# A change to a kernel

A Trainium2 kernel in raw Bass. Each change is traced through the code before it is run; then its result is given, and at the end why.

## The inputs

From the reference program:

~~~python
kernel_name = 'mk_decoder_preln_d2_seqx_r4_165c09'
~~~

The reference program's inputs, by name, type and shape:

~~~text
x: float32 [16, 128, 256]
ctx_1024: float32 [16, 128, 256]
itok_Bx1xSx1_0_63: int32 [16, 1, 128, 1]
mask_BxSxS2_bf0: bool [16, 128, 128]
L0_attn_qk: float32 [256, 256]
L0_attn_ov: float32 [256, 256]
L0_xattn_Wq: float32 [256, 256]
L0_xattn_bq: float32 [256]
L0_xattn_Wk: float32 [256, 256]
L0_xattn_bk: float32 [256]
L0_xattn_Wv: float32 [256, 256]
L0_xattn_bv: float32 [256]
L0_ffn_w_router: float32 [256, 16]
L0_ffn_b_router: float32 [16]
L0_ffn_w1: float32 [1024, 256]
L0_ffn_b1: float32 [1024]
L0_ffn_w2: float32 [256, 1024]
L0_ffn_b2: float32 [256]
L1_attn_w_qkv: float32 [768, 256]
L1_attn_b_qkv: float32 [768]
L1_attn_w_o: float32 [256, 256]
L1_attn_b_o: float32 [256]
L1_xattn_ln_q_w: float32 [256]
L1_xattn_ln_q_b: float32 [256]
L1_xattn_w_q: float32 [256, 256]
L1_xattn_b_q: float32 [256]
L1_xattn_ln_k_w: float32 [256]
L1_xattn_ln_k_b: float32 [256]
L1_xattn_w_k: float32 [256, 256]
L1_xattn_b_k: float32 [256]
L1_xattn_ln_v_w: float32 [256]
L1_xattn_ln_v_b: float32 [256]
L1_xattn_w_v: float32 [256, 256]
L1_xattn_b_v: float32 [256]
L1_xattn_ln_o_w: float32 [256]
L1_xattn_ln_o_b: float32 [256]
L1_xattn_w_o: float32 [256, 256]
L1_xattn_b_o: float32 [256]
L1_ffn_gate_weight: float32 [8, 256]
L1_ffn_w_gate: float32 [8, 128, 256]
L1_ffn_w_up: float32 [8, 128, 256]
L1_ffn_w_down: float32 [8, 256, 128]
L1_ffn_ws_gate: float32 [256, 256]
L1_ffn_ws_up: float32 [256, 256]
L1_ffn_ws_down: float32 [256, 256]
~~~

## The kernel

This version passes the check below. Parts that the changes do not touch are left out, as marked.

~~~python
from contextlib import ExitStack
import numpy as np
import concourse.bass as bass
from concourse import mybir
P = 128
F32 = mybir.dt.float32
BF16 = mybir.dt.bfloat16
F16 = mybir.dt.float16
U8 = mybir.dt.uint8
I32 = mybir.dt.int32
ALU = mybir.AluOpType
ACT = mybir.ActivationFunctionType
AX = mybir.AxisListType
B, S, D = 16, 128, 256
C = D // P
H, DH = 16, 16
PAIRS = B // 2
T = 2 * S
NB, BLOCK, TOPB = 16, 64, 4
FF = NB * BLOCK // P
# ... lines 21 to 45 left out
def program(nc, x, ctxT, ctx, tokq, tokk, mask, maskT, ident, causal, causalT, vec, rows, lnb, before, blank,
# ... lines 47 to 49 left out
    with stack:
# ... lines 51 to 94 left out
        xnT = [sb(f"xnT{r}", [P, C, T]) for r in range(3)]
# ... lines 96 to 99 left out
        drained = {n: sem(f"drained_{n}") for n in names}
# ... lines 101 to 105 left out
        mxT = [sb(f"mxT{r}", [H, S]) for r in two]
        pr = [sb(f"pr{r}", [P, 4, S]) for r in range(4)]
        oT = [sb(f"oT{r}", [P, 4, S]) for r in two]
# ... lines 109 to 129 left out
        hT = [sb(f"hT{r}", [P, FF, T]) for r in two]
        seen = hT[1][:].rearrange("p a b -> p (a b)").bitcast(BF16)[:, 0:B * S].rearrange("p (b s) -> p b s", b=B)
        hidden = hT[1][:].rearrange("p a b -> p (a b)").bitcast(BF16)[:, B * S:2 * B * S].rearrange("p (b s) -> p b s", b=B)
        maskT8 = hT[1][:].rearrange("p a b -> p (a b)").bitcast(U8)[:, 4 * B * S // 2:3 * B * S].rearrange("p (b s) -> p b s", b=B)
        tk = hT[0][:].rearrange("p a b -> p (a b)").bitcast(I32).rearrange("p (b s) -> p b s", b=B)
        parts = [hT[i // 2][:].rearrange("p a b -> p (a b)")[:, (i % 2) * 1024:(i % 2 + 1) * 1024]
# ... lines 136 to 146 left out
        xtT = [t[:].rearrange("p c t -> p (c t)")[:, 0:D] for t in xnT]
        flat = [t[:].rearrange("p a s -> p (a s)") for t in oT]
# ... lines 149 to 151 left out
        yt = [pr[r][:].rearrange("p a s -> p (a s)")[:, 0:D] for r in range(4)]
        flat = [qM[r // 2][:, r % 2].rearrange("p i t -> p (i t)") for r in range(4)]
        flat += [va[r // 2][:, r % 2].rearrange("p h d -> p (h d)") for r in range(4)]
        flat += [hT[r // 4][:].rearrange("p a b -> p (a b)")[:, (r % 4) * 2 * D:(r % 4 + 1) * 2 * D] for r in range(8)]
# ... lines 156 to 168 left out
        flat = [t[:].rearrange("p a s -> p (a s)") for t in pr + oT] + [t[:].rearrange("p j d -> p (j d)") for t in hd]
# ... lines 170 to 189 left out
        flat = pr[0][:].rearrange("p a s -> p (a s)")
        over_step = flat[:, 0:E * (REGION // P)].rearrange("p (e m) -> p e m", e=E)
        over_upto = flat[:, E * (REGION // P):E * (REGION // P) + E * E].rearrange("p (a e) -> p a e", a=E)
        flat = [t[:].rearrange("p a s -> p (a s)")[:, 0:TILES * (E - 1)].rearrange("p (t e) -> p t e", e=E - 1) for t in pr[1:3]]
# ... lines 194 to 209 left out
        ri_done, warmed, clipped, masked_done, s_causT, s_maskT, s_seen = sems(
            "ri_done warmed clipped masked_done s_causT s_maskT s_seen")
# ... lines 212 to 239 left out
        UNITS = 5 * PAIRS + 1
        ATT = {1: 0, 3: 1, 4: 2}
        def stage(U):
            return U // PAIRS if 0 <= U < UNITS else None
# ... lines 244 to 247 left out
        def attends(U):
            return stage(U) in ATT
        def shifted(U):
            return attends(U)
        def masked(U, n):
            before = sum(len(DVE_MASKED[masking(V)]) for V in range(PAIRS, U) if attends(V))
# ... lines 254 to 260 left out
        def earlier(U, j):
            return (U, 0) if j else (U - 1, 1)
        def following(U, j):
            return (U + 1, 0) if j else (U, 1)
# ... lines 265 to 271 left out
        def full(*what):
            b, n = spot[what]
            return filled[b], n
        def emptied(*what):
            b, n = spot[what]
            return drained[b], n
        def xp(p):
            return X[:, 2 * p:2 * p + 2, :]
        def xs(p, j):
            return X[:, 2 * p + j, :]
        def over(ap, n):
            return ap.unsqueeze(1).to_broadcast([P, n, ap.shape[1]])
        def along(ap, n):
            return ap.unsqueeze(2).to_broadcast([P, ap.shape[1], n])
        def four(b):
            return bank[b][:, :].rearrange("p (a s) -> p a s", a=4)
        def twice(b):
# ... lines 289 to 294 stand in the diff
        def _(pe):
            mm, tr = nc.tensor.matmul, nc.tensor.transpose
            def turn_pair(b, src):
                for c in range(C):
                    for j in two:
                        o = c * T + j * S
                        last = tr(bank[b][:, o:o + S], src[:, j, c * P:(c + 1) * P], idn[:])
                last.then_inc(filled[b], 1)
            def across(b, w, moving, col=0):
                for o in range(C):
                    for c in range(C):
                        last = mm(bank[b][:, o * T:(o + 1) * T], w[:, c, col + o * P:col + (o + 1) * P],
                                  moving[:, c, :], start=c == 0, stop=c == C - 1)
                last.then_inc(filled[b], 1)
            def along_tokens(b, still, w, n=D, col=0):
                for j in two:
                    for c in range(C):
# ... lines 312 to 314 left out
            def turn_x(W):
                b, n = begin("pj", "xT", W)
                pe.wait_ge(drained[b], n - 1)
                if stage(W) == 4:
                    pe.wait_ge(*emptied("o", W - PAIRS))
                    turn_pair(b, xp(W % PAIRS))
                else:
                    pe.wait_ge(xn_done, normed(W))
                    turn_pair(b, xn[W % 4])
            def query0(W):
                b, n = begin("pj", "q", W)
                pe.wait_ge(drained[b], n - 1)
                pe.wait_ge(*emptied("xT", W))
                across(b, Wqk, xnT[W % 3])
            def scores0(U):
# ... lines 330 to 332 left out
                for j in two:
                    s = slice(j * S, (j + 1) * S)
                    for c in range(C):
                        last = mm(bank[b][:, s], qT[U % 2][:, c, s], xnT[U % 3][:, c, s],
# ... lines 337 to 360 left out
            def preload(b, masks, p, j):
                mm(bank[b][:, :], idnb[:], masks[:, 2 * p + j:2 * p + j + 1, :].to_broadcast([P, 4, S]),
                   start=True, stop=False, skip_group_check=True)
            def by_query(U, j):
# ... lines 365 to 378 left out
                for c in range(C):
                    for i in two:
                        for b, strip, added in sides:
                            o = (2 * c + i) * S
                            last = mm(bank[b][:, o:o + S], qM[U % 2][strip, c, i, s], kM[U % 2][strip, c, i, s],
                                      start=not added, stop=True, skip_group_check=True)
                            if (c, i) == (C - 1, 1):
                                last.then_inc(filled[b], 1)
            def turn_maxima(U, j):
                b, n = begin("pj" if (U, j) == (3 * PAIRS, 0) else "ov", "mT", U, j)
                pe.wait_ge(drained[b], n - 1)
                pe.wait_ge(*emptied("n", U, 4 * j + 3))
                tr(bank[b][0:H, 0:S], mx[j][:], idn[:]).then_inc(filled[b], 1)
            def by_key(U, j):
                f, p = U // PAIRS, U % PAIRS
                masks = {1: None, 3: None, 4: mbT1}[f]
                sides = []
                for n in range(4 * j, 4 * j + 4):
                    b, k = begin("sc", "s", U, n)
                    pe.wait_ge(drained[b], k - 1)
                    added = masks is not None and n not in DVE_MASKED[masking(U)]
                    if added:
                        preload(b, masks, p, j)
                    sides.append((b, slice(32 * (n % 4), 32 * (n % 4) + 32), added))
                pe.wait_ge(s_shift[j], 32 * (att(U) + 1))
                s = slice(j * S, (j + 1) * S)
                for c in range(C):
                    for i in two:
                        for b, strip, added in sides:
                            o = (2 * c + i) * S
                            last = mm(bank[b][:, o:o + S], kM[U % 2][strip, c, i, s], qM[U % 2][strip, c, i, s],
                                      start=not added, stop=True, skip_group_check=True)
                            if (c, i) == (C - 1, 1):
                                last.then_inc(filled[b], 1)
            def count_hidden(i):
                b, n = begin("pj", "hidden", i)
                pe.wait_ge(drained[b], n - 1)
                if i == 0:
                    pe.wait_ge(s_seen, 1)
                    pe.wait_ge(s_counts, 1)
                mm(bank[b][:, :], onesb[:], seen[:, 4 * i:4 * i + 4, :], start=True, stop=True).then_inc(filled[b], 1)
            def probs_times_values(U, j):
                b, k = begin("ov", "O", U, j)
                pe.wait_ge(drained[b], k - 1)
                pe.wait_ge(*emptied("v", U))
                for g in range(4):
                    if U // PAIRS == 1 and g < 2:
                        pe.wait_ge(clipped, 4 * att(U) + 2 * j + g + 1)
                    else:
# ... lines 428 to 434 stand in the diff
                pe.wait_ge(drained[b], n - 1)
                pe.wait_ge(*emptied("O", U, j))
                for g in range(4):
                    last = tr(bank[b][:, g * S:(g + 1) * S], oT[j][:, g, :], idn[:])
                last.then_inc(filled[b], 1)
            def key1(W):
                b, n = begin("pj", "k", W)
                pe.wait_ge(drained[b], n - 1)
                pe.wait_ge(s_ct[W % 2], 16 * (W % PAIRS // 2 + 1))
                across(b, Wk0, cT[W % 2])
            def query1(W):
                b, n = begin("pj", "q", W)
                pe.wait_ge(drained[b], n - 1)
                pe.wait_ge(*emptied("xT", W))
                across(b, Wq0, xnT[W % 3])
            def value1(W):
# ... lines 451 to 453 left out
            def router(W):
                b, n = begin("pj", "r", W)
                pe.wait_ge(drained[b], n - 1)
                pe.wait_ge(*emptied("xT", W))
                along_tokens(b, xnT[W % 3], Wr0, NB)
# ... lines 459 to 465 left out
            def up2(U, c):
                b, n = begin("sc", "h", U, c)
                pe.wait_ge(drained[b], n - 1)
                if c == 0:
                    pe.wait_ge(*emptied("xT", U))
                for d in range(C):
                    last = mm(bank[b][:, 0:T], W1[:, d, c * P:(c + 1) * P], xnT[U % 3][:, d, :],
                              start=d == 0, stop=d == C - 1)
                last.then_inc(filled[b], 1)
            def down2(U, m):
# ... lines 476 to 480 left out
                for d in range(4 * (m % 2), 4 * (m % 2) + 4):
                    pe.wait_ge(kept_hidden, 4 * (U % PAIRS) + d // 2 + 1)
                    last = mm(bank[b][:, j * D:(j + 1) * D], hT[U % 2][:, d, j * S:(j + 1) * S], W2[:, d, :],
# ... lines 484 to 486 left out
            def query3(W):
                b, n = begin("pj", "q", W)
                pe.wait_ge(drained[b], n - 1)
                pe.wait_ge(*emptied("xT", W))
                across(b, Wqkv, xnT[W % 3], 0)
            def key3(W):
                b, n = begin("pj", "k", W)
                pe.wait_ge(drained[b], n - 1)
                pe.wait_ge(*emptied("xT", W))
                across(b, Wqkv, xnT[W % 3], D)
            def value3(W):
                b, n = begin("pj", "v", W)
                pe.wait_ge(drained[b], n - 1)
                along_tokens(b, xnT[W % 3], Wqkv, D, 2 * D)
            def turn_heads(U):
                b, n = begin("pj", "hT", U)
# ... lines 503 to 506 left out
            def output3(U):
                b, n = begin("pj", "o", U)
                pe.wait_ge(drained[b], n - 1)
                pe.wait_ge(*emptied("hT", U))
# ... lines 511 to 529 left out
            def query4(W):
                b, n = begin("pj", "q", W)
                pe.wait_ge(drained[b], n - 1)
                pe.wait_ge(*emptied("xT", W))
                along_tokens(b, xnT[W % 3], Wx[:, 0])
# ... lines 535 to 548 left out
            def output4(U):
                b, n = begin("pj", "o", U)
                pe.wait_ge(drained[b], n - 1)
                pe.wait_ge(*emptied("hT", U))
# ... lines 553 to 563 left out
            def rank(p):
# ... lines 565 to 571 left out
                mm(bank[b][:, 0:2 * E], strictb[:], chosen[:].rearrange("p j e -> p (j e)"), start=True, stop=False,
                   skip_group_check=True)
                mm(bank[b][:, 0:2 * E], onesb[:], over(counted[:, p, :], 2), start=False, stop=False,
                   skip_group_check=True)
                mm(bank[b][:, E:2 * E], onesb[:], chosen[:, 0, :], start=False, stop=True,
                   skip_group_check=True).then_inc(filled[b], 1)
# ... lines 578 to 628 left out
                pe.wait_ge(drained[b], n - 1)
                pe.wait_ge(*emptied("xt", t))
                pe.wait_ge(picked_gu, t + 1)
                for i in two:
                    for c in range(C):
                        last = mm(bank[b][:, i * P:(i + 1) * P], tile_gu[t % 2][:, c, i * EI:(i + 1) * EI],
                                  xtT[t % 3][:, c * P:(c + 1) * P], start=c == 0, stop=c == C - 1)
                last.then_inc(filled[b], 1)
            def expert_down(t, at):
                b, n = begin("ov", "y", t)
                pe.wait_ge(drained[b], n - 1)
                pe.wait_ge(*emptied("gu", t))
                mm(bank[b][:, 0:D], htT[t % 3], Wdown[:, bass.ds(at, D)], start=True, stop=True).then_inc(filled[b], 1)
            def half(U, j):
                Z, N = earlier(U, j), following(U, j)
                f = stage(U)
                if f == 0 and j == 0:
# ... lines 646 to 651 stand in the diff
                    for i in range(4):
                        down2(U - 1, i)
                if U == 5 * PAIRS - 1:
                    shared_up(0, j)
                dense(U, 2 * j)
                (part0, part2)[j](U)
                if shifted(U):
                    by_key(U, j)
                if shifted(N[0]):
                    turn_maxima(*N)
                if shifted(Z[0]):
# ... lines 663 to 668 stand in the diff
                    up2(U, 2 * m + 1)
                    if stage(U - 1) == 2:
                        down2(U - 1, m)
            def part0(U):
                f = stage(U + 1)
                if f == 0:
                    query0(U + 1)
                elif f == 1:
                    query1(U + 1)
                elif f == 2:
                    router(U + 1)
                elif f == 3:
                    query3(U + 1)
                elif f == 4:
                    turn_q(U + 1)
                if late(U, 35) is not None:
                    gate(late(U, 35))
                if stage(U + 2) == 4:
                    key4(U + 2)
                if late(U, 36) is not None:
                    rank(late(U, 36))
                if U == FOLD + 2:
                    center(0)
            def part1(U):
                f = stage(U + 1)
                if f == 1:
                    value1(U + 1)
                elif f == 3:
                    value3(U + 1)
                elif f == 4:
                    value4(U + 1)
                if stage(U - 1) in (3, 4):
                    turn_heads(U - 1)
                if stage(U + 2) in (3, 4):
                    turn_x(U + 2)
                if stage(U - 1) == 0:
                    turn_probs0(U - 1)
                if stage(U - 2) == 0:
                    output0(U - 2)
                if U == FOLD + 2:
                    center(1)
            def part2(U):
                if stage(U - 1) == 3 and U != 4 * PAIRS - 2:
                    output3(U - 1)
                if stage(U + 2) == 4:
                    query4(U + 2)
                if U == 2 * PAIRS - 1:
                    fold(0)
                if U == 3 * PAIRS:
                    center(2)
                    center(3)
            def part3(U):
                if stage(U + 2) == 3:
                    key3(U + 2)
                if stage(U - 1) == 4:
                    output4(U - 1)
                if U == 4 * PAIRS - 2:
                    output3(U - 1)
                if stage(U + 2) == 4:
                    turn_k(U + 2)
                if stage(U - 1) == 0:
                    context0(U - 1)
                if stage(U + 2) == 1:
                    key1(U + 2)
                if U in (PAIRS - 1, PAIRS + 1, PAIRS + 3, PAIRS + 5):
                    count_hidden((U - PAIRS + 1) // 2)
                if U == 2 * PAIRS - 1:
                    fold(1)
# ... lines 737 to 743 stand in the diff
                if U == 2 * PAIRS:
                    fold(3)
            pe.wait_ge(s_still, 1)
            for i in range(STIRS):
                mm(bank["sc3"][:, 0:P], ones[:], ones[:], start=True, stop=True)
            pe.wait_ge(s_const, 48)
            for U in range(-3, UNITS - 1):
                if U == -1:
                    pe.wait_ge(s_w[0], 16)
                if U == 0:
                    pe.wait_ge(s_ov, 16)
                if U == PAIRS - 2:
                    pe.wait_ge(s_w[1], 64)
                if U == PAIRS - 1:
                    pe.wait_ge(s_mb, 1)
                    pe.wait_ge(s_bf, 1)
# ... lines 760 to 772 left out
            Z = UNITS - 2
            probs_times_values(Z, 1)
            gate(5)
            turn_out(Z, 1)
            shared_up(1, 0, (0,))
            turn_heads(Z)
            rank(4)
            shared_up(1, 0, (1,))
            output4(Z)
# ... lines 782 to 825 left out
        def _(dve):
# ... lines 827 to 841 left out
            def x_stats(W):
# ... lines 843 to 845 left out
                elif f == 2:
# ... lines 847 to 855 left out
            def softmax0(U):
# ... lines 857 to 861 left out
                v.tensor_tensor(sh[r][:], bank[b][:, 0:T].rearrange("p (j s) -> p j s", j=2),
                                over(caus[:], 2), ALU.add).then_inc(drained[b], 1)
# ... lines 864 to 868 left out
                dve.wait_ge(sm0_done, U + 1)
                v.reciprocal(rin0[U % 2][:], rsum[U % 2][:]).then_inc(ri0_done, 1)
            def residual0(U):
                b, n = spot["o0", U]
                dve.wait_ge(ri0_done, U + 1)
                dve.wait_ge(filled[b], n)
                for j in two:
                    last = v.scalar_tensor_tensor(xs(U, j), bank[b][:, j * D:(j + 1) * D],
                                                  rin0[U % 2][:, j:j + 1], xs(U, j), ALU.mult, ALU.add)
                last.then_inc(drained[b], 1)
            def add_mask(U, n):
                p = U % PAIRS
                b, k = spot["s", U, n]
                dve.wait_ge(filled[b], k)
                if U // PAIRS == 1:
                    v.tensor_tensor(four(b), four(b), over(hidden[:, 2 * p + n // 4, :], 4), ALU.min).then_inc(masked_done, 1)
                else:
# ... lines 886 to 892 stand in the diff
                some = seen[:, 4 * i:4 * i + 4, :]
                dve.wait_ge(filled[b], n)
                v.scalar_tensor_tensor(some, some, float(S), four(b), ALU.mult, ALU.is_le).then_inc(drained[b], 1)
                dve.wait_ge(drained[b], n)
                v.tensor_scalar(hidden[:, 4 * i:4 * i + 4, :], some, 1.0, -NEG, ALU.subtract, ALU.mult)
            def maxima(U, j):
                f, p = U // PAIRS, U % PAIRS
                for n in range(4 * j, 4 * j + 4):
                    b, k = spot["n", U, n]
                    dst = columns(j, n % 4)
                    dve.wait_ge(filled[b], k)
                    if f == 4 and n in DVE_MAXED[masking(U)]:
                        side = mb1[:, 2 * p + j, :]
                        for c in range(C):
                            for i in two:
                                some = bank[b][:, (2 * c + i) * S:(2 * c + i + 1) * S]
                                last = v.tensor_tensor_reduce(some, some, side, -1.0, 3.0e38, ALU.add, ALU.min, dst[:, c, i:i + 1])
# ... lines 910 to 913 left out
            def norm_heads(U, j):
                b, k = spot["OT", U, j]
                src = bank[b][:, :].rearrange("p (h d) -> p h d", h=H)
                dve.wait_ge(filled[b], k)
                v.reciprocal(rin[j][:], src[:, :, DH:DH + 1].rearrange("p h o -> p (h o)")).then_inc(ri_done, 1)
                if U // PAIRS == 1:
                    dve.wait_ge(heads_added, max(U % PAIRS - 1, 0))
                dve.wait_ge(ri_done, 2 * att(U) + j + 1)
                v.tensor_tensor(hd[U % 2][:, j, :].rearrange("p (h d) -> p h d", h=H), src[:, :, 0:DH],
                                along(rin[j][:], DH), ALU.mult).then_inc(drained[b], 1)
# ... lines 924 to 952 left out
            def router_logits(W):
# ... lines 954 to 956 left out
                v.tensor_tensor(lg[:], bank[b][:, 0:2 * NB].rearrange("p (j e) -> p j e", j=2),
                                over(R("br"), 2), ALU.add).then_inc(drained[b], 1)
# ... lines 959 to 976 left out
            def keep_hidden(U, q):
# ... lines 978 to 981 left out
                some = hT[U % 2][:, 2 * q:2 * q + 2, :]
# ... lines 983 to 1001 left out
            def biased(W, i):
                p = W % PAIRS
                b, n = spot["qk"[i], W]
                scale = (rstd[W % 2], crs[p])[i]
# ... lines 1006 to 1011 left out
                for j in two:
                    last = v.scalar_tensor_tensor(rt[:, i, j, :], bank[b][:, j * D:(j + 1) * D], scale[:, j:j + 1],
# ... lines 1014 to 1069 left out
            def table():
# ... lines 1071 to 1074 left out
                v.tensor_tensor(over_step, along(cnt[:], REGION // P), over(R("steps"), E), ALU.is_gt).then_inc(step_done, 1)
# ... lines 1076 to 1078 left out
                v.tensor_tensor(over_upto, over(many[:], E), R("upto").rearrange("p (a e) -> p a e", a=E),
# ... lines 1080 to 1083 left out
                v.tensor_tensor(behind, over(reach[:, 0:E - 1], TILES), along(R("tile"), E - 1),
# ... lines 1085 to 1087 left out
                v.tensor_tensor(tiles_behind, behind, over(many[:, 0:E - 1], TILES), ALU.mult).then_inc(behind_done, 1)
# ... lines 1089 to 1127 left out
                dve.wait_ge(filled[b], n)
                if t >= 4:
                    dve.wait_ge(s_yt[t % 4], 16 * (t // 4))
                v.tensor_copy(yt[t % 4], bank[b][:, 0:D]).then_inc(drained[b], 1)
            def targets(t):
                dve.wait_ge(s_xt[t % 6], 16 * (t // 6 + 1))
                v.scalar_tensor_tensor(ids[:, t:t + 1], xt[t % 6][:, D:D + 1], lane_row[:, t:t + 1],
                                       xt[t % 6][:, D + 1:WIDE], ALU.not_equal, ALU.add).then_inc(ids_done, 1)
            def routed_added(p, b, k):
                if k == 0:
                    dve.wait_ge(s_routed[p], 32)
                else:
                    dve.wait_ge(half_added[p], b % 2 + 1)
                v.scalar_tensor_tensor(X[:, b, :], routed[b][:, k, :], comb[:, b, k:k + 1], X[:, b, :], ALU.mult,
                                       ALU.add).then_inc((half_added, added)[k][p], 1)
            def half(U, j):
                f = stage(U)
# ... lines 1145 to 1150 stand in the diff
                    if U == 0:
                        x_norm(2)
                    softmax0(U)
                (part0, part2)[j](U)
                if shifted(U):
# ... lines 1156 to 1169 stand in the diff
                    residual("y2", U - 1)
                if stage(U + 1) == 2:
                    router_logits(U + 1)
                if stage(U + 2) == 4:
                    biased(U + 2, 1)
                if late(U, 36) is not None:
                    take_ranks(late(U, 36))
                if U == FOLD + 2:
                    centered(0)
            def part1(U):
                if stage(U + 2) == 3:
                    x_norm(U + 2)
                if attends(U + 1):
                    values(U + 1)
                if stage(U - 1) == 4:
                    head_stats(U - 1, 1)
                if late(U, 36) is not None:
                    settle(late(U, 36))
                if stage(U - 1) == 0:
                    inverse_sums0(U - 1)
                if stage(U) == 0 and U > 0:
                    x_norm(U + 2)
                if stage(U - 2) == 0:
                    residual0(U - 2)
                if U == FOLD + 2:
                    centered(1)
            def part2(U):
                if stage(U - 1) == 3 and U != 4 * PAIRS - 2:
                    residual("o", U - 1)
                if stage(U + 2) == 4:
                    biased(U + 2, 0)
                if stage(U + 1) == 2:
                    router_choice(U + 1)
                if U == 2 * PAIRS - 1:
                    unfolded(0)
                if U == 3 * PAIRS:
                    centered(2)
                    centered(3)
            def part3(U):
                if U in (PAIRS - 1, PAIRS + 1, PAIRS + 3, PAIRS + 5):
                    note_seen((U - PAIRS + 1) // 2)
                if U == 2 * PAIRS - 1:
                    unfolded(1)
                    unfolded(2)
                if U == 4 * PAIRS - 2:
                    residual("o", U - 1)
                if stage(U) == 4:
                    head_stats(U, 0)
                if stage(U - 1) == 4:
                    residual("o", U - 1)
                if stage(U) == 2 and stage(U - 1) == 2:
                    residual("y2", U - 1)
                if U == 2 * PAIRS:
                    unfolded(3)
            def alone0(U):
# ... lines 1225 to 1236 left out
                if U == PAIRS - 1:
                    dve.wait_ge(s_maskT, 16)
                    v.tensor_scalar(seen, maskT8, 1.0, None, ALU.mult).then_inc(s_seen, 1)
# ... lines 1240 to 1256 left out
            def mask_rows(U, h):
# ... lines 1258 to 1261 left out
                if U in (4, 6):
# ... lines 1263 to 1266 left out
                    v.scalar_tensor_tensor(into, into, NEG, over((caus, causT)[U // 5][:], B // 2), ALU.mult,
# ... lines 1268 to 1271 left out
            Z = UNITS - 2
            norm_heads(Z, 1)
            head_stats(Z, 1)
# ... lines 1275 to 1278 left out
            residual("o", Z)
# ... lines 1280 to 1328 left out
        def _(act):
            a = nc.scalar.activation
            def copy_out(dst, *what, scale=1.0):
                b, n = spot[what]
                act.wait_ge(filled[b], n)
                src = bank[b][0:dst.shape[0], 0:int(np.prod(dst.shape[1:]))]
                if len(dst.shape) == 3:
                    src = src.rearrange("p (a b) -> p a b", b=dst.shape[-1])
                a(dst, src, ACT.Copy, scale=scale).then_inc(drained[b], 1)
            def exps0(U):
                r = U % 2
                act.wait_ge(nmx0_done, U + 1)
                for j in two:
                    last = a(pr0[r][:, j, :], sh[r][:, j, :], ACT.Exp, bias=nmx[r][:, j:j + 1], scale=1.0 / 16.0,
                             accum_out=rsum[r][:, j:j + 1])
                last.then_inc(sm0_done, 1)
            def exps(U, n):
                b, k = spot["s", U, n]
# ... lines 1347 to 1363 stand in the diff
                for c in range(C):
                    for i in two:
                        last = a(dst[:, c, i, :], bank[b][:, c * T:(c + 1) * T], ACT.Identity, bias=shift[:, 2 * c + i:2 * c + i + 1],
                                 scale=V(scale, i))
                last.then_inc(drained[b], 1)
            def queries(W):
                f = int(stage(W) == 3)
                apart(qM[W % 2], "q", W, ("quarter", "sixteenth")[f], bq[f])
            def keys(W):
                o = VEC[("bk0", "bk1")[stage(W) == 3]][0]
                apart(kM[W % 2], "k", W, "mine", vecs[:, o:o + 2 * C])
            def turned(dst, name, W, scale, shift=None):
                b, n = spot[name, W]
                act.wait_ge(filled[b], n)
                src = bank[b][:, :].rearrange("p (c t) -> p c t", c=C)
                for i in two:
                    last = a(dst[:, :, i, :], src, ACT.Identity, scale=V(scale, i), bias=0.0 if shift is None else V(shift, i))
                last.then_inc(drained[b], 1)
            def hidden2(U, c):
# ... lines 1383 to 1386 left out
                a(hT[U % 2][:, c, :], bank[b][:, 0:T], ACT.Relu, bias=V("b1", c)).then_inc(drained[b], 1)
            def router_exp(W):
                act.wait_ge(lsh_done, W % PAIRS + 1)
                a(le[:, :, 0:NB], lsh[:], ACT.Exp).then_inc(le_done, 1)
            def turned5(p):
                if p == 4:
                    act.wait_ge(s_init, 2 * (9 + 18) * 16)
                copy_out(kept_xT[p], "xT5", p)
            def gates(p):
# ... lines 1396 to 1398 left out
                a(eg[:], bank[b][:, 0:2 * E].rearrange("p (j e) -> p j e", j=2), ACT.Exp,
                  scale=-1.0).then_inc(drained[b], 1)
            def shared_silu(p, e):
                b, n = spot["e", p, e]
                i = SH * p + e
                act.wait_ge(filled[b], n)
                if i >= 2:
                    act.wait_ge(*emptied("e", p - 1, e))
                a(sg[i % 2], bank[b][:, 0:T], ACT.Silu).then_inc(sg_done, 1)
            def pick_weights(t):
                at = act.value_load(who_at[0:1, t:t + 1], min_val=0, max_val=(E - 1) * D)
                a(tile_gu[t % 2], Wgu[:, :, bass.ds(at, 2 * EI)], ACT.Copy).then_inc(picked_gu, 1)
            def hidden_silu(t):
                b, n = spot["gu", t]
                act.wait_ge(filled[b], n)
                if t >= 2:
                    act.wait_ge(*emptied("gu", t - 2))
                a(sgt[t % 2], bank[b][:, 0:P], ACT.Silu).then_inc(sgt_done, 1)
            def half(U, j):
                Z, N = earlier(U, j), following(U, j)
# ... lines 1419 to 1424 stand in the diff
                    copy_out(oT[Z[1]][:], "O", *Z)
                if U == 5 * PAIRS - 1:
                    shared_silu(0, j)
                dense(U, 2 * j)
# ... lines 1429 to 1437 stand in the diff
                    copy_out(mxT[N[1]][:], "mT", *N)
                dense(U, 2 * j + 1)
                (part1, part3)[j](U)
            def dense(U, m):
                if stage(U) == 2:
                    hidden2(U, 2 * m)
                    hidden2(U, 2 * m + 1)
            def part0(U):
                f = stage(U + 1)
                if f == 0:
                    copy_out(qT[(U + 1) % 2], "q", U + 1)
                elif f in (1, 3):
                    queries(U + 1)
                elif f == 4:
                    turned(qM[(U + 1) % 2], "qT", U + 1, "quarter")
                if late(U, 35) is not None:
                    gates(late(U, 35))
            def part1(U):
                if stage(U - 1) in (3, 4):
                    copy_out(hdT[(U - 1) % 2], "hT", U - 1)
                if stage(U + 2) in (3, 4):
                    copy_out(xnT[(U + 2) % 3][:], "xT", U + 2)
                if stage(U - 1) == 0:
                    copy_out(pT0[(U - 1) % 2][:], "p0", U - 1)
                if stage(U + 1) == 2:
                    router_exp(U + 1)
            def part2(U):
                pass
            def part3(U):
                f = stage(U + 2)
                if f in (1, 3):
                    keys(U + 2)
                elif f == 4:
                    turned(kM[U % 2], "kT", U + 2, "mine", "unit")
                if stage(U - 1) == 0:
                    copy_out(cnT[(U - 1) % 2], "c0", U - 1)
                if stage(U + 1) == 2:
# ... lines 1475 to 1481 stand in the diff
            for U in range(-3, UNITS - 1):
                if U == PAIRS - 1:
                    act.wait_ge(s_bf, 1)
                for j in two:
                    half(U, j)
            Z = UNITS - 2
            copy_out(oT[1][:], "O", Z, 1)
            gates(5)
            copy_out(hdT[Z % 2], "hT", Z)
            shared_silu(1, 0)
            turned5(6)
            shared_silu(1, 1)
            gates(6)
            shared_silu(2, 0)
            turned5(7)
            shared_silu(2, 1)
# ... lines 1498 to 1505 left out
            for t in range(-2, TILES):
                if 0 <= t:
                    hidden_silu(t)
                if t + 2 < TILES:
                    copy_out(xtT[(t + 2) % 3], "xt", t + 2)
# ... lines 1511 to 1516 left out
        def _(pool):
# ... lines 1518 to 1538 left out
            def x_norm(W):
                p = W % PAIRS
                pool.wait_ge(rstd_done, W + 1)
                pool.wait_ge(*full("c0" if stage(W - 4) == 0 else "xT", W - 4))
# ... lines 1543 to 1546 left out
            def rotate(W, i):
# ... lines 1548 to 1550 left out
                g.tensor_tensor(side, src, over(R(("cosq", "cosk")[i]), 2 * H), ALU.mult).then_inc(rc_done, 1)
                sine = over(R(("sinq", "sink")[i]), 2 * H)
# ... lines 1553 to 1557 left out
            def x_plus(W):
                f, p = W // PAIRS, W % PAIRS
                if f == 4:
                    pool.wait_ge(mv_done, W + 1)
                    pool.wait_ge(*full("xT", W))
# ... lines 1563 to 1568 left out
                g.tensor_tensor(xp(p), xp(p), over(row, 2), ALU.add).then_inc(xadd, 1)
# ... lines 1570 to 1593 left out
            def slot(U, m):
                (part0, part1, part2, part3)[m](U)
            def part0(U):
                if whole(U + 2):
                    x_inverse(U + 2)
                if stage(U) == 1:
                    x_norm(U + 2)
                if stage(U) == 2:
                    p = U % PAIRS
                    inverse(cmv[p], cve, crs[p], cmv_done, cve_done, crs_done, p)
                if U == FOLD + 1:
                    scale_weights(3)
            def part1(U):
                if stage(U + 2) == 4:
                    rotate(U + 2, 1)
                if late(U, 34) is not None:
                    p = late(U, 34)
                    inverse(mv5[p % 2], ve5, rstd5[p % 2], mv5_done, ve5_done, rstd5_done, p)
            def part2(U):
                if stage(U - 1) == 4:
                    inverse(hmv[(U - 1) % 2], hve, hrs[(U - 1) % 2], hmv_done, hve_done, hrs_done, (U - 1) % PAIRS)
                if stage(U + 2) == 4:
                    rotate(U + 2, 0)
                if late(U, 36) is not None:
                    count(late(U, 36))
                    scatter(late(U, 36))
                if stage(U - 1) == 1:
                    add_heads(U - 1)
                if U == FOLD:
                    scale_weights(1)
            def part3(U):
                if stage(U + 2) in (2, 3, 4):
                    x_plus(U + 2)
                if U == 2 * PAIRS - 1:
                    scale_weights(0)
                if U == FOLD:
                    scale_weights(2)
# ... lines 1631 to 1676 left out
        def _(sp):
# ... lines 1678 to 1711 left out
            def shift(U, j):
                sp.wait_ge(*emptied("mT", U, j))
                for i in two:
                    sp.dma_start(qM[U % 2][16 * (1 - i):P:32, :, i, j * S:(j + 1) * S],
                                 mxT[j][8 * i:8 * i + 8, :]).then_inc(s_shift[j], 16)
            for U in range(PAIRS - 1, 2 * PAIRS):
                for j in two:
                    N = following(U, j)
                    if stage(N[0]) == 1:
                        shift(*N)
# ... lines 1722 to 1730 left out
            def spread(U):
# ... lines 1732 to 1735 left out
                if p == 0:
                    sp.wait_ge(*full("O", U - 1, 1))
                elif p == 1:
# ... lines 1739 to 1768 left out
            for U in range(3 * PAIRS - 1, UNITS - 1):
                for j in two:
                    if j == 1:
                        contexts(U)
                    N = following(U, j)
                    if shifted(N[0]):
                        shift(*N)
# ... lines 1776 to 1796 left out
def kernel(**inputs):
# ... lines 1798 to 1823 left out
    def apart(a, other=np.zeros((P, 2), one)):
        return np.where(mine[:, None, :], cols(a)[:, :, None], other[:, None, :]).reshape(P, -1)
# ... lines 1826 to 1857 left out
        before=np.triu(np.ones((P, P), one), 1), blank=blank,
# ... lines 1859 to 1879 left out
~~~

## The check

Each version is built for the chip and then run in the instruction-level simulator with its race detector on. The run must end, and the outputs must be finite and agree with the reference within bounds. A version can fail by a data race, a semaphore race, a deadlock, NaN or inf, wrong values, a read of memory that it has not written, or a refusal by the build. The simulator fills memory that was never written with NaN and refuses most reads of bytes that still belong to an earlier tile.

## Change 1, to the kernel above

~~~diff
--- before.py
+++ after.py
@@ -289,6 +289,9 @@
             return bank[b][:, :].rearrange("p (j d) -> p j d", j=2)
         def columns(j, g):
             return mx[j][:].rearrange("p (i g c) -> p g c i", i=2, g=4)[:, g]
+        other = hT[0][:].rearrange("p a b -> p (a b)").rearrange("p (g a s) -> p g a s", g=4, a=4)
+        def probs(U, n):
+            return other[:, n - 4] if U // PAIRS == 1 and n >= 4 else pr[n % 4][:]
         def by_head(ap):
             return ap.rearrange("p j (h d) -> p (j h) d", d=DH)
         @block.tensor
@@ -428,7 +431,7 @@
                         pe.wait_ge(*emptied("s", U, 4 * j + g))
                     for i in range(4):
                         last = mm(bank[b][32 * i:32 * i + 32, g * S:(g + 1) * S], va[U % 2][:, j, 4 * g + i, :],
-                                  pr[g][:, i, :], start=True, stop=True, skip_group_check=True)
+                                  probs(U, 4 * j + g)[:, i, :], start=True, stop=True, skip_group_check=True)
                 last.then_inc(filled[b], 1)
             def turn_out(U, j):
                 b, n = begin("pj", "OT", U, j)
@@ -646,6 +649,9 @@
                     scores0(U)
                 if shifted(N[0]):
                     by_query(*N)
+                if f == 1:
+                    masked_half(U, j)
+                    return
                 if attends(Z[0]):
                     probs_times_values(*Z)
                 if stage(U - 1) == 2 and f != 2 and j == 0:
@@ -663,6 +669,24 @@
                     turn_out(*Z)
                 dense(U, 2 * j + 1)
                 (part1, part3)[j](U)
+            def masked_half(U, j):
+                Z, N = earlier(U, j), following(U, j)
+                if j == 0:
+                    part0(U)
+                else:
+                    turn_x(U + 2)
+                by_key(U, j)
+                if attends(Z[0]):
+                    probs_times_values(*Z)
+                if shifted(N[0]):
+                    turn_maxima(*N)
+                if j == 0:
+                    part1(U)
+                else:
+                    part2(U)
+                    part3(U)
+                if attends(Z[0]):
+                    turn_out(*Z)
             def dense(U, m):
                 if stage(U) == 2:
                     up2(U, 2 * m)
@@ -737,7 +761,7 @@
                     fold(2)
                 if stage(U + 1) == 2:
                     turn_dropped(U + 1)
-                if stage(U + 2) in (0, 1, 2):
+                if stage(U + 2) in (0, 1, 2) and stage(U) != 1:
                     turn_x(U + 2)
                 if late(U, 34) is not None:
                     turn5(late(U, 34))
@@ -886,7 +910,7 @@
                     v.tensor_tensor(four(b), four(b), over(mbT1[:, 2 * p + n // 4, :], 4), ALU.add).then_inc(masked_done, 1)
             def clip(U, n):
                 dve.wait_ge(warmed, 4 * att(U) + 2 * (n // 4) + n % 4 + 1)
-                v.tensor_tensor(pr[n % 4][:], pr[n % 4][:], over(seen[:, 2 * (U % PAIRS) + n // 4, :], 4),
+                v.tensor_tensor(probs(U, n), probs(U, n), over(seen[:, 2 * (U % PAIRS) + n // 4, :], 4),
                                 ALU.min).then_inc(clipped, 1)
             def note_seen(i):
                 b, n = spot["hidden", i]
@@ -1145,6 +1169,9 @@
                 Z, N = earlier(U, j), following(U, j)
                 if shifted(N[0]):
                     maxima(*N)
+                if stage(Z[0]) == 1:
+                    for n in (4 * Z[1], 4 * Z[1] + 1):
+                        clip(Z[0], n)
                 if U == 5 * PAIRS - 1:
                     shared_gated(0, j)
                 if f == 0 and j == 0:
@@ -1156,14 +1183,13 @@
                     for n in range(4 * j, 4 * j + 4):
                         if n in DVE_MASKED[masking(U)]:
                             add_mask(U, n)
-                if f == 1:
-                    for n in (4 * j, 4 * j + 1):
-                        clip(U, n)
-                if shifted(Z[0]):
+                if shifted(Z[0]) and f != 1:
                     norm_heads(*Z)
                 if j == 1 and late(U, 35) is not None:
                     choose(late(U, 35))
                 (part1, part3)[j](U)
+                if shifted(Z[0]) and f == 1:
+                    norm_heads(*Z)
                 (alone0, alone1)[j](U)
             def part0(U):
                 if stage(U - 1) == 2 and stage(U) != 2:
@@ -1347,17 +1373,27 @@
                 act.wait_ge(filled[b], k)
                 if n in DVE_MASKED[masking(U)]:
                     act.wait_ge(masked_done, masked(U, n))
-                a(pr[n % 4][:], four(b), ACT.Exp).then_inc(drained[b], 1)
-            def below(U, j):
+                a(probs(U, n), four(b), ACT.Exp).then_inc(drained[b], 1)
+            def masked_half(U, j):
+                Z, N = earlier(U, j), following(U, j)
+                if j == 0:
+                    part0(U)
+                else:
+                    copy_out(xnT[(U + 2) % 3][:], "xT", U + 2)
                 for n in (4 * j, 4 * j + 1):
                     b, k = spot["s", U, n]
                     act.wait_ge(filled[b], k)
-                    a(pr[n % 4][:], four(b), ACT.Relu, scale=-1.0).then_inc(drained[b], 1)
+                    a(probs(U, n), four(b), ACT.Relu, scale=-1.0).then_inc(drained[b], 1)
+                if attends(Z[0]):
+                    copy_out(oT[Z[1]][:], "O", *Z)
+                for n in (4 * j, 4 * j + 1):
+                    act.wait_ge(*emptied("s", U, n))
+                    a(probs(U, n), probs(U, n), ACT.Exp, scale=-1.0).then_inc(warmed, 1)
                 for n in (4 * j + 2, 4 * j + 3):
                     exps(U, n)
-                for n in (4 * j, 4 * j + 1):
-                    act.wait_ge(*emptied("s", U, n))
-                    a(pr[n % 4][:], pr[n % 4][:], ACT.Exp, scale=-1.0).then_inc(warmed, 1)
+                if shifted(N[0]):
+                    copy_out(mxT[N[1]][:], "mT", *N)
+                (part1, part3)[j](U)
             def apart(dst, name, W, scale, shift):
                 b, n = spot[name, W]
                 act.wait_ge(filled[b], n)
@@ -1419,6 +1455,9 @@
                 f = stage(U)
                 if f == 0 and j == 0:
                     exps0(U)
+                if f == 1:
+                    masked_half(U, j)
+                    return
                 if attends(Z[0]):
                     if Z == (3 * PAIRS, 0):
                         act.wait_ge(kept_hidden, 4 * PAIRS)
@@ -1429,9 +1468,7 @@
                 (part0, part2)[j](U)
                 if (U, j) == (3 * PAIRS, 0):
                     act.wait_ge(kept_hidden, 4 * (PAIRS - 1))
-                if f == 1:
-                    below(U, j)
-                elif shifted(U):
+                if shifted(U):
                     for n in range(4 * j, 4 * j + 4):
                         exps(U, n)
                 if shifted(N[0]):
@@ -1475,7 +1512,7 @@
                     if (U + 1) % PAIRS >= 2:
                         act.wait_ge(s_kept, 16 * ((U + 1) % PAIRS - 1))
                     copy_out(nmT[(U + 1) % 2], "nm", U + 1)
-                if f in (0, 1, 2):
+                if f in (0, 1, 2) and stage(U) != 1:
                     copy_out(xnT[(U + 2) % 3][:], "xT", U + 2)
                 if late(U, 34) is not None:
                     turned5(late(U, 34))
~~~

### Trace

1. Hunks in order.
   - Shared code: `other` views hT[0] as [P,4,4,128]. `probs(U,n)` gives `other[:, n-4]` for stage 1 with n>=4, else `pr[n%4]`.
   - PE `probs_times_values`: the moving operand becomes `probs(U, 4*j+g)`.
   - PE `half`: stage 1 branches to `masked_half` after `by_query`. Its order is part0 or `turn_x(U+2)`, `by_key`, `probs_times_values(Z)`, `turn_maxima(N)`, part1 or part2+part3, `turn_out(Z)`.
   - PE part3: no `turn_x` when stage(U)==1.
   - DVE: `clip` uses `probs`, and clips Z (the previous half) after `maxima`. In stage 1 `norm_heads(Z)` moves behind part1/part3.
   - ACT: `exps` uses `probs`. `masked_half` replaces `below`, and the xT copy moves to the front of j=1.

2. Shapes. FF = 16*64/128 = 8 and T = 256, so hT[0] holds 2048 elements per partition. `other` needs 4*4*128 = 2048, an exact fit. `other[:, n-4]` is [P,4,S] like `pr[r][:]`. ACT and DVE access it in SBUF and PE reads it from SBUF, all legal. For stages 3 and 4, (4j+g)%4 = g, so the operand is the old one.

3. Who else holds hT[0]? `tk` is an early token buffer and `parts` views the same bytes; the lines that read them are left out. The first write through `other` is ACT at (8,1). The printed calls on DVE that raise `s_mb` name U in (4, 6). ACT's write follows `filled` of s(8,4), which PE raises after turn_maxima(8,1), and that waits for DVE's maxima(8,1), behind those calls in DVE order. No printed line uses hT[0] in stage 1.

4. Does stage 2 overwrite `other` too soon? `hidden2(16, 0)` writes hT[0] on ACT. In half(16,0) ACT first does `copy_out(oT[...], "O", 15, 1)`, which waits for the last matmul of `probs_times_values(15,1)`, the last reader. PE had waited for `clipped`, so clip(15,4) and clip(15,5) are over as well. hidden2(17) overwrites `seen` in hT[1] later in ACT order, so it is covered by the same wait.

5. WAR on pr and `other`. At (9,0) ACT's Relu writes pr[0] before the copy of O(8,1). The last reader of pr is ptv(8,0), whose O copy ACT made in (8,1), waiting on `filled`. At (9,1) Relu writes `other[:,0]`; its reader ptv(8,1) was covered by ACT's copy in (9,0). The same alternation holds at (15,0) and (15,1). At (8,0) nothing attends at Z=(7,1), so no copy is needed.

6. Semaphore counts. ACT raises `warmed` for n = 0,1,4,5 in order. Clip waits 4*att+2*(n//4)+n%4+1: for U=8 that is 1,2,3,4, and for U=15 it is 29..32. Clips for (15,1) run in DVE half(16,0), since stage(Z[0])==1 is tested outside any f==1 branch. PE waits `clipped` at 4*att+2j+g+1, the same numbers. All 32 clips occur.

7. Can PE, ACT and DVE wait in a ring at (9,0)? PE: by_query(9,1), query1(10), by_key(9,0), ptv(8,1), turn_maxima(9,1), value1(10), output0(7), turn_out(8,1). DVE: maxima(9,1) needs by_query. Clip(8,4) and clip(8,5) need ACT's previous half. Any add_mask needs by_key, then come values(10), residual0(7) and norm_heads(8,1), following PE's order. ACT: queries(10), two Relus, copy O(8,1), two exps, exps 2 and 3, copy mT(9,1). O(8,1) needs only clips DVE makes before add_mask. by_key's `s_shift[0]` comes from mT(9,0), copied in (8,1). No ring closes.

8. (9,1): PE starts with by_query(10,0), whose sc banks are emptied by ACT's (9,0) work. Then turn_x(11) waits `xn_done`. Pool makes x_norm(11) in part0(9), behind `full("c0", 7)`, filled by PE part3(8). Could its statistics come too late, now that turn_x is earlier? The DVE call site of x_stats is left out. However, in stage 0 DVE itself runs x_norm(U+2) in part1(U), and Pool's x_inverse(U+2) sits in part0(U), so the statistics belong ahead of that point. Even DVE's whole half(U,0) needs nothing from PE beyond half(U,0). Pool's preceding add_heads(7) is not called, and at later U add_heads(U-2) in part2(U-1) needs norm_heads(U-2,1), made in DVE half(U-1,0).

9. xnT: the copy at (U,1) writes xnT[(U+2)%3] = xnT[(U-1)%3]. Its readers for W=U-1 ended with query1(U-1) in part0(U-2), or for U=8 with scores0(7). ACT waits `filled` of xT(U+2), later in PE order. The Trainium skill's TensorE page says matmuls start and complete in program order, so that increment covers the reads. turn_x(9) remains in (7,1), turn_x(10..17) run in the new place and turn_x(18) in part3(16): none missing or doubled, on ACT also.

10. va: values(U+1) writes va[(U+1)%2], which ptv(U-1,1) reads. DVE waits `filled` of v(U+1), and value1(U+1) is in part1, behind ptv(U-1,1). kM: keys(U+2) overwrites kM[U%2], but key1 follows by_key(U,1) on PE. qM: query1(U+1) follows by_key(U-1,1). oT: ptv(Z) on PE comes after turn_out of the same oT two halves back. All ordered.

11. U=15, j=1: DVE's unfolded(0) in part2 precedes add_mask(15,6..7), while PE's fold(0) now follows by_key and ptv(15,0). Does fold(0) wait on those masks? ptv(15,0) needs clips that DVE makes before part2, plus emptied s(15,0..3). by_key(15,1) needs those same drains. fold's body is left out, but its place on PE depends on nothing behind unfolded(0). Then ACT's exps 6 and 7 get their masks. DVE's unfolded(1), unfolded(2), norm_heads(15,0) match PE's fold(1), fold(2), turn_out(15,0). In (16,0) DVE does router_logits(17), then norm_heads(15,1); PE does part0, then turn_out, matching.

12. pj at (8,1): PE fills xT(10), c0(7), k(10), OT(8,0), while ACT drains xT(10), k(10), c0(7). With two banks k(10) would take xT's bank, already drained, and OT would take c0's, drained after keys(10). With more banks it is looser. ov holds O(Z) then mT(N) on both PE and ACT.

13. ACT's in-place Exp reads what its Relu wrote: `act.wait_ge(*emptied("s", U, n))` waits for Relu's completion. Clip waits `warmed`. note_seen(i) at U=7,9,11,13 changes rows 4i..4i+3, used from U=8+2i. The delayed clip(9,4..5) at (10,0) reads row 3, finished at U=7.

14. No fault follows from the printed lines. The riskiest new access is stage 1 writing hT[0]: the O copy ahead of `hidden2` closes its end, while its beginning rests partly on unseen users of `tk` and `parts`. The forecast is a pass, with a race or deadlock in the omitted code as the residue.

Verdict before the run: it passes the check (chance of passing: 80 in 100).

### Result

The version passed the check. It also gave the right result on a Trainium2 chip.

## Why change 1 passed

A near version failed with a data race:

~~~text
RaceCondition: Single-core race (core 0)
READ(kM0) without proper synchronization with prior op WRITE(kM0) which is Activation instruction #74, but this READ is only synchronized with Activation instructions through #72.
Prior Instruction I-9511 : ACT Activation wait:S[filled_pj1]>=14 out=[dt.float32@kM0_set:[[1024, 128], [1, 256]]] in=[dt.float32@pj1_set:[[512, 128], [1, 256]], dt.float32@vecs_set+4:[[57, 128], [1, 1]], dt.float32@vecs_set+32:[[57, 128], [1, 1]], 0] func=ActivationFunctionType.Identity 
[cut]
~~~

From that version to this one:

~~~diff
--- before.py
+++ after.py
@@ -674,6 +674,6 @@
                 if j == 0:
                     part0(U)
-                elif stage(U + 2) == 1:
-                    key1(U + 2)
+                else:
+                    turn_x(U + 2)
                 by_key(U, j)
                 if attends(Z[0]):
@@ -753,5 +753,5 @@
                 if stage(U - 1) == 0:
                     context0(U - 1)
-                if stage(U + 2) == 1 and stage(U) == 0:
+                if stage(U + 2) == 1:
                     key1(U + 2)
                 if U in (PAIRS - 1, PAIRS + 1, PAIRS + 3, PAIRS + 5):
@@ -762,5 +762,5 @@
                 if stage(U + 1) == 2:
                     turn_dropped(U + 1)
-                if stage(U + 2) in (0, 1, 2):
+                if stage(U + 2) in (0, 1, 2) and stage(U) != 1:
                     turn_x(U + 2)
                 if late(U, 34) is not None:
@@ -1379,6 +1379,6 @@
                 if j == 0:
                     part0(U)
-                elif stage(U + 2) == 1:
-                    keys(U + 2)
+                else:
+                    copy_out(xnT[(U + 2) % 3][:], "xT", U + 2)
                 for n in (4 * j, 4 * j + 1):
                     b, k = spot["s", U, n]
@@ -1503,5 +1503,5 @@
             def part3(U):
                 f = stage(U + 2)
-                if f == 3 or f == 1 and stage(U) == 0:
+                if f in (1, 3):
                     keys(U + 2)
                 elif f == 4:
@@ -1513,5 +1513,5 @@
                         act.wait_ge(s_kept, 16 * ((U + 1) % PAIRS - 1))
                     copy_out(nmT[(U + 1) % 2], "nm", U + 1)
-                if f in (0, 1, 2):
+                if f in (0, 1, 2) and stage(U) != 1:
                     copy_out(xnT[(U + 2) % 3][:], "xT", U + 2)
                 if late(U, 34) is not None:
~~~

The easiest place to break is `kM[U % 2]`. `keys(U + 2)` writes it, because U and U+2 have the same parity, and `by_key(U, 1)` is the last reader of the old pair's keys.

Here PE runs `by_key(U, j)` first and reaches `key1(U + 2)` only in `part3`. On ACT, `apart` opens with `act.wait_ge(filled[b], n)`, which `key1`'s last matmul raises. The Trainium skill's TensorE page says matmuls start and complete in program order. That increment therefore also covers every matmul of `by_key(U, 1)` before the overwrite.

The near version put `key1(U + 2)` ahead of `by_key(U, j)` for j = 1, and `keys(U + 2)` at the front of ACT's half. Nothing then held the write back until the old keys were read, and `by_key(U, 1)` could meet the keys of U+2.

The message names WRITE(kM0), an Identity activation waiting on `filled_pj1` with `vecs` operands, which fits `keys`. The unordered READ is not shown; likely it is the matmul of `by_key(8, 1)`, with `keys(10)` as the writer. The READ was synchronised with ACT only through #72, short of the write, #74.

The deciding rule comes from the code: two `kM` buffers, refilled two units ahead, need the refill's producer behind the last reader where the producer's increment is all that releases the overwrite. The message confirms the missing order. What the near version's race does on a chip is not run.

The trace in hindsight. The forecast was right. Step 10 decided it: "key1 follows by_key(U,1) on PE" is exactly the order the near version lacked. Step 9 supplied the completion rule that makes the order sufficient.



Steps 3, 8, 11 and 12 leaned on left-out lines: the readers of `tk` and `parts`, the call site of `x_stats`, the body of `fold` with the contents of `DVE_MASKED`, and the number of pj banks. The pass shows that none of these gave a reported race or a deadlock in this version.

To carry over. When a refill of a buffer indexed by parity is moved within a half, check that the matmul whose increment releases the overwrite still stands after the last matmul that reads the old contents.
